# A change to a kernel

A Trainium2 kernel in raw Bass. Each change is traced through the code before it is run; then its result is given, and at the end why.

## The inputs

From the reference program:

~~~python
kernel_name = 'mk_gnn_resnorm_d1_gnn_r8_827ac8'
_drawn_inputs = setup_inputs
def setup_inputs(seed: int=0):
    np.random.seed(seed)
    _w = jnp.asarray
    def _rec_inputs():
        import jax
        import jax.numpy as jnp
        _gk = jax.random.key(seed)
        x = -0.000202 + 1 * jax.random.normal(jax.random.fold_in(_gk, 1), (12500, 64), jnp.float32)
        src = jax.random.randint(jax.random.fold_in(_gk, 2), (200000,), 0, 12500, jnp.int32)
        dst = jnp.minimum((12500 * jax.random.uniform(jax.random.fold_in(_gk, 3), (200000,)) ** 2.0).astype(jnp.int32), 99999)
        _o = jnp.argsort(dst, stable=True)
        src = src[_o]
        dst = dst[_o]
        edge_attr_41 = -0.000138925 + 0.999911 * jax.random.normal(jax.random.fold_in(_gk, 12), (200000, 41), jnp.float32)
        return (x, src, dst, edge_attr_41)
    x, src, dst, edge_attr_41 = _rec_inputs()
    def _L0_gnn_setup():
        import jax, jax.numpy as jnp
        import numpy as np
        N_NODES = 12500
        N_EDGES = 150000
        NODE_F = 64
        EDGE_F = 41
        EPS = 1e-05
        def _bn(x, gamma, beta):
            m = x.mean(axis=0)
            v = x.var(axis=0)
            return gamma * (x - m) * jax.lax.rsqrt(v + EPS) + beta
        key = jax.random.key(seed)
        ks = jax.random.split(key, 12)
        cat = 2 * NODE_F + EDGE_F
        return {'node_feats': jax.random.normal(ks[0], (N_NODES, NODE_F), dtype=jnp.float32), 'edge_feats': jax.random.normal(ks[1], (N_EDGES, EDGE_F), dtype=jnp.float32), 'src': jax.random.randint(ks[2], (N_EDGES,), 0, N_NODES, dtype=jnp.int32), 'dst': jax.random.randint(ks[3], (N_EDGES,), 0, N_NODES, dtype=jnp.int32), 'W1': jax.random.normal(ks[4], (NODE_F, cat), dtype=jnp.float32) / np.sqrt(cat), 'b1': jnp.zeros((NODE_F,), dtype=jnp.float32), 'W2': jax.random.normal(ks[5], (NODE_F, cat), dtype=jnp.float32) / np.sqrt(cat), 'b2': jnp.zeros((NODE_F,), dtype=jnp.float32), 'g1': jnp.ones((NODE_F,), dtype=jnp.float32), 'bt1': jnp.zeros((NODE_F,), dtype=jnp.float32), 'g2': jnp.ones((NODE_F,), dtype=jnp.float32), 'bt2': jnp.zeros((NODE_F,), dtype=jnp.float32), 'g3': jnp.ones((NODE_F,), dtype=jnp.float32), 'bt3': jnp.zeros((NODE_F,), dtype=jnp.float32)}
    _L0_gnn_all = _L0_gnn_setup()
    _L0_gnn_in = {k: v for k, v in _L0_gnn_all.items() if k in ('W1', 'b1', 'W2', 'b2', 'g1', 'bt1', 'g2', 'bt2', 'g3', 'bt3')}
    del _L0_gnn_all
    return {'x': x, 'src': src, 'dst': dst, 'edge_attr_41': edge_attr_41, 'L0_gnn_W1': _L0_gnn_in['W1'], 'L0_gnn_b1': _L0_gnn_in['b1'], 'L0_gnn_W2': _L0_gnn_in['W2'], 'L0_gnn_b2': _L0_gnn_in['b2'], 'L0_gnn_g1': _L0_gnn_in['g1'], 'L0_gnn_bt1': _L0_gnn_in['bt1'], 'L0_gnn_g2': _L0_gnn_in['g2'], 'L0_gnn_bt2': _L0_gnn_in['bt2'], 'L0_gnn_g3': _L0_gnn_in['g3'], 'L0_gnn_bt3': _L0_gnn_in['bt3']}
def setup_inputs(seed=0):
    import zlib
    import numpy as np
    out = dict(_drawn_inputs(seed))
    spreads = {'L0_gnn_b1': (0.0, 2.0),
     'L0_gnn_b2': (0.0, 0.1),
     'L0_gnn_g1': (1.0, 0.6),
     'L0_gnn_bt1': (0.0, 0.8),
     'L0_gnn_g2': (1.0, 0.6),
     'L0_gnn_bt2': (0.0, 2.0),
     'L0_gnn_g3': (1.0, 0.2),
     'L0_gnn_bt3': (0.0, 0.1)}
    factors = {}
    for name, (base, spread) in spreads.items():
        noise = np.random.default_rng([zlib.crc32(name.encode()), seed]).standard_normal(out[name].shape)
        drawn = base * np.exp(spread * noise) if base else spread * noise
        out[name] = jnp.asarray(drawn.astype(out[name].dtype))
    for name, factor in factors.items():
        out[name] = (out[name] * factor).astype(out[name].dtype)
    return out
~~~

## The kernel

This version passes the check below. Parts that the changes do not touch are left out, as marked.

~~~python
import numpy as np
import concourse.bass as bass
from concourse import mybir
from contextlib import ExitStack
F32 = mybir.dt.float32
I32 = mybir.dt.int32
ALU = mybir.AluOpType
ACT = mybir.ActivationFunctionType
AX = mybir.AxisListType
N_NODES, N_EDGES, F, EDGE_F = 12500, 200000, 64, 41
EPS = 1e-5
P = 128
HALF = 512
TILES = HALF // P
GROUPS = N_EDGES // (2 * HALF)
CHUNK = 3
CHUNKS = GROUPS // CHUNK
T_HALF = (N_EDGES - GROUPS * 2 * HALF) // 2
T_P = 80
T_TILES = T_HALF // T_P
HALVES = 2 * GROUPS + 2
MAIN = GROUPS * 2 * HALF
NODE_TILES = -(-N_NODES // P)
N_PAD = NODE_TILES * P
WIN = 84
WINDOWS = -(-N_NODES // WIN)
# ... lines 27 to 32 stand in the diff
PLAIN_MAX = 40.0
class Halves:
    def __init__(self, half, tile):
        self.half, self.tile, self.tiles = half, tile, half // tile
FULL, RAGGED = Halves(HALF, P), Halves(T_HALF, T_P)
def after(eng, sem, count):
    if isinstance(count, int) and count <= 0:
        return
    eng.wait_ge(sem, count)
def rounds(eng, total, slots, body):
    for s in range(slots):
        body(s, s, 0)
    turns = total // slots
    with eng.Fori(1, turns) as i:
        for s in range(slots):
            body(i * slots + s, s, i)
    for s in range(total - turns * slots):
        body(turns * slots + s, s, turns)
class Item:
    def __init__(self, c, slot, turn):
        self.c, self.slot, self.turn = c, slot, turn
        ragged = isinstance(c, int) and c == CHUNKS
        self.size, self.groups = (RAGGED, 1) if ragged else (FULL, CHUNK)
    def cols(self, buf):
        return buf[:] if self.size is FULL else buf[:, 0, 0:self.size.half]
def pipeline(eng, slots, lag, body):
    def step(t, s, turn):
        def back(k):
            c = t - k
            if isinstance(c, int) and not 0 <= c <= CHUNKS:
                return None
            return Item(c, (s - k) % slots, turn + (s - k) // slots)
        body(back)
    turns = CHUNKS // slots
    for t in range(2 * slots):
        step(t, t % slots, t // slots)
    with eng.Fori(2, turns) as i:
        for s in range(slots):
# ... lines 71 to 77 stand in the diff
        def dram(name, shape, dt=F32):
            return nc.dram_tensor(name, shape, dt, kind="Internal").ap()
        q_table = dram("q_table", [N_PAD, F])
        p_table = dram("p_table", [N_PAD, F])
        dst_f = dram("dst_f", [1, N_EDGES])
        base_f = dram("base_f", [1, HALVES])
        base_i = dram("base_i", [1, HALVES], I32)
# ... lines 85 to 88 left out
        def keep(name, shape, dt=F32):
            return ctx.enter_context(nc.sbuf_tensor(name, shape, dt))
        def sem(name):
            return ctx.enter_context(nc.semaphore(name))
# ... lines 93 to 111 left out
        bumps = sem("bumps")
        agg = keep("agg", [P, N_PAD])
        C_SLOTS = 12
        chunks = ctx.enter_context(ExitStack())
        s_all = chunks.enter_context(nc.sbuf_tensor("s_all", [P, C_SLOTS, CHUNK, HALF], F32))
        s_in = [s_all[:, s] for s in range(C_SLOTS)]
        EARLY = 8
        early = [agg[:, n * CHUNK * HALF:(n + 1) * CHUNK * HALF].rearrange("p (k w) -> p k w", k=CHUNK) for n in range(EARLY)]
        stage = ExitStack()
# ... lines 121 to 132 stand in the diff
            d_in = [d_two[s // 2][s % 2 * F:s % 2 * F + 1] for s in range(S)]
            near_one = [sb(f"near_one{s}", [P, TILES, WIN]) for s in range(S)]
            base_all = sb("base_all", [P, HALVES])
            z_sb = [sb(f"z_sb{s}", [P, HALF]) for s in range(S)]
            hot = sb("hot", [WIN, 2, HALF])
            qw_in = sb("qw_in", [WIN, F])
            w_edge = sb("w_edge", [2 * E_ROWS, P])
            w_rows = sb("w_rows", [P, P])
# ... lines 141 to 165 left out
            z_ps = [stage.enter_context(nc.psum_tensor(f"z_ps{s}", [P, HALF], F32)) for s in range(2)]
            xg_ps = [stage.enter_context(nc.psum_tensor(f"xg_ps{s}", [P, HALF], F32)) for s in range(2)]
            d_ps = stage.enter_context(nc.psum_tensor("d_ps", [P, 2, HALF], F32))
            q_ps = [stage.enter_context(nc.psum_tensor(f"q_ps{s}", [P, 4, 2 * F], F32)) for s in range(2)]
            p_ps = [z_ps[s][:].rearrange("p (b w) -> p b w", b=4) for s in range(2)]
            pair = q_ps[0][:, 0, :]
            iota_ps = q_ps[1][:].rearrange("p b w -> p (b w)")[:, 0:WIN]
            tiles_in, tiles_cast, places_made, iota_set, near_made = (
                sem(n) for n in ("tiles_in", "tiles_cast", "places_made", "iota_set", "near_made"))
            near_stored = [sem(f"near_stored{s}") for s in range(S)]
            src_in, dst_in, w_in, w_in2 = sem("src_in"), sem("dst_in"), sem("w_in"), sem("w_in2")
            x_loaded = [sem(f"x_loaded{n}") for n in range(BLOCKS)]
            q_stored = sem("q_stored")
# ... lines 179 to 184 stand in the diff
            q_loaded = [sem(f"q_loaded{s}") for s in range(S)]
            gathered = [sem(f"gathered{s}") for s in range(S)]
            z_stored = [sem(f"z_stored{s}") for s in range(S)]
            idx_ready, turned, xg_ready, dst_spread, hot_ready = (
                sem(n) for n in ("idx_ready", "turned", "xg_ready", "dst_spread", "hot_ready"))
            z_ready, z_copied, z_counted = sem("z_ready"), sem("z_copied"), sem("z_counted")
            z_ahead = sem("z_ahead")
# ... lines 192 to 202 stand in the diff
                sp.dma_start(src_idx[:], src_t).then_inc(src_in, 16)
                sp.dma_start(dst_hi, dst_h).then_inc(dst_in, 16)
                sp.dma_start(dst_ri[:], dst_hr).then_inc(dst_in, 16)
                sp.dma_start(w_q[:], w_dst).then_inc(w_in, 16)
                sp.dma_start(w_rows[:], w_src).then_inc(w_in, 16)
                sp.dma_start(b1_all[:], b1.partition_broadcast(P)).then_inc(w_in, 16)
                for n in range(BLOCKS):
                    sp.dma_start(x_in[n], xt[n]).then_inc(x_loaded[n], 16)
                sp.dma_start(dst_ti, dst_t).then_inc(tiles_in, 16)
                sp.dma_start(dst_tri, dst_r).then_inc(tiles_in, 16)
                sp.dma_start(src_idx_r[:], src_r).then_inc(w_in2, 16)
                sp.dma_start(w_edge[:], w_edges).then_inc(w_in2, 16)
                for n, v in enumerate((g1, bt1, g2, bt2, g3, bt3)):
                    for h in range(2):
                        sp.dma_start(gb[h * F:(h + 1) * F, n:n + 1], v.rearrange("(f a) -> f a", a=1)).then_inc(w_in2, 16)
# ... lines 218 to 220 left out
                sp.dma_start(dst_f[:, MAIN:].rearrange("a (p w) -> (a p) w", p=2), dst_rrf[:, 0, :]).then_inc(bases_out, 16)
# ... lines 222 to 227 left out
                sp.dma_start(base_s[:], base_i).then_inc(bases_in, 16)
                sp.dma_start(reach_row[:], reach).then_inc(bases_in, 16)
                sp.dma_start(base_all[:], base_f.rearrange("a h -> (a h)").partition_broadcast(P)).then_inc(bases_in, 16)
                def fetch_ahead(n):
# ... lines 232 to 248 stand in the diff
                        sp.dma_start(e_in[s][:, 0:size.half], e_ragged).then_inc(loaded[s], 16)
                    sp.dma_start(d_in[s][:, :, 0:size.half],
                                 dst_f[:, bass.ds(g * 2 * HALF, 2 * size.half)].rearrange("a (h w) -> a h w", h=2)).then_inc(loaded[s], 16)
                    if not general:
                        for h in range(2):
                            base = sp.value_load(base_s[:, bass.ds(g * 2 + h, 1)], min_val=0, max_val=N_PAD - WIN)
                            sp.dma_start(q_in[s][:, h, :], q_table[bass.ds(base, WIN), :]).then_inc(q_loaded[s], 16)
                    else:
                        with sp.Fori(0, WINDOWS) as w:
# ... lines 258 to 268 stand in the diff
                    for g in range(GROUPS + 1 - S, GROUPS):
                        store_near(g, g % S)
                    for s in range(S):
                        sp.wait_ge(near_stored[s], 16 * (-(-(GROUPS - s) // S)))
                    sp.wait_ge(z_ahead, 16 * (EARLY + C_SLOTS))
                sp.wait_ge(q_stored, 16 * BLOCKS)
                sp.wait_ge(flag_set, 1)
                spread = sp.value_load(flag[:], min_val=0, max_val=1)
                with sp.If(spread < 1):
                    all_groups(False)
                with sp.Else():
                    all_groups(True)
# ... lines 281 to 291 stand in the diff
                                                  in_offset=bass.IndirectOffsetOnAxis(ap=idx[s][0:size.tile, j:j + 1], axis=0)
                                                  ).then_inc(gathered[s], 16)
                for t in (ident, fold):
                    gp.memset(t[:], 0.0).then_inc(masks, 1)
                gp.memset(ones[:], 1.0).then_inc(made, 1)
                gp.iota(iota_row[:], [[1, WIN]], base=0, channel_multiplier=0, allow_small_or_imprecise_dtypes=True).then_inc(made, 1)
                gp.iota(iota_p[:], [[0, 1]], base=0, channel_multiplier=1, allow_small_or_imprecise_dtypes=True).then_inc(made, 1)
                gp.iota(win_col[:], [[WIN, WINDOWS]], base=0, channel_multiplier=1, allow_small_or_imprecise_dtypes=True).then_inc(made, 1)
                for n, (t, off) in enumerate(((ident, 0), (fold, 0), (fold, -F), (fold, F))):
                    gp.wait_ge(masks, 2 + n)
# ... lines 302 to 315 stand in the diff
                for n in range(BLOCKS):
                    pe.wait_ge(x_loaded[n], 16)
                    for i, part in enumerate(PARTS_OF_BLOCK):
                        after(pe, q_biased, 2 * n + i - 1)
                        for b in range(part.start, part.stop):
                            mm = pe.matmul(q_ps[i][:, b - part.start, :], x_in[n][:, b, :], w_q[:], start=True, stop=True)
                        mm.then_inc(projected, 1)
                        after(pe, p_copied, 2 * n + i - 1)
                        for b in range(part.start, part.stop):
                            mm = pe.matmul(p_ps[i][:, b - part.start, :], x_in[n][:, b, :], w_rows[:], start=True, stop=True)
                        mm.then_inc(p_projected, 1)
                pe.wait_ge(p_copied, 2 * BLOCKS)
                pe.wait_ge(w_in2, 14 * 16)
                pe.wait_ge(made, 4)
                pe.wait_ge(masks, 6)
                def window(s, w, which):
# ... lines 332 to 338 stand in the diff
                    for h in range(2):
                        mm = pe.matmul(d_ps[0:WIN, h, 0:w], ones[s % 2 * F:s % 2 * F + 1, 0:WIN], d_in[s][:, h, 0:w], start=True, stop=True)
                    mm.then_inc(dst_spread, 1)
                    after(pe, z_copied, g - 1)
                    pe.matmul(z_ps[s % 2][:, 0:w], w_edge[:], e_in[s][:, 0:w], start=True, stop=False)
                    if not general:
                        pe.wait_ge(q_loaded[s], 32 * turn + 32)
                        pe.wait_ge(hot_ready, g + 1)
                        window(s, w, lambda h: q_in[s][:, h, :]).then_inc(hot_used, 1)
                    else:
                        pe.sem_inc(bumps, 1)
                        with pe.Fori(0, WINDOWS) as k:
# ... lines 351 to 357 stand in the diff
                    if isinstance(g, int) and g < S:
                        after(pe, xg_ready, g - 1)
                        for t in range(size.tiles):
                            mm = pe.transpose(xg_ps[s % 2][:, t * size.tile:(t + 1) * size.tile], edges(t), eye)
                        mm.then_inc(turned, 1)
# ... lines 363 to 374 stand in the diff
                with pe.If(spread < 1):
                    all_groups(False)
                with pe.Else():
                    pe.sem_inc(win_used, 1)
                    all_groups(True)
            @blk.scalar
            def _(act):
                q_view, p_view = (table.rearrange("(p n b) f -> n p (b f)", p=P, b=2 * PAIRS) for table in (q_table, p_table))
                for n in range(BLOCKS):
                    for i, part in enumerate(PARTS_OF_BLOCK):
                        act.wait_ge(p_projected, 2 * n + i + 1)
                        act.activation(p_out[n][:, part, :], p_ps[i][:, 0:part.stop - part.start, :], ACT.Copy).then_inc(p_copied, 1)
                    act.wait_ge(p_copied, 2 * n + 2)
                    act.dma_start(p_view[n], p_out[n].rearrange("p b f -> p (b f)")).then_inc(p_stored, 16)
# ... lines 389 to 394 left out
                def copy_z(g, s, turn, size):
                    act.wait_ge(z_ready, g + 1)
                    after(act, z_counted, g - S + 1)
                    after(act, z_stored[s], 16 * turn)
                    act.activation(z_sb[s][:, 0:size.half], z_ps[s % 2][:, 0:size.half], ACT.Copy).then_inc(z_copied, 1)
# ... lines 400 to 411 stand in the diff
                act.wait_ge(aggr, 3)
                act.activation(tmp[:, 7:8], tmp[:, 6:7], ACT.Sqrt).then_inc(rooted, 1)
                act.preload_act_table_set("sigmoid_and_others")
            @blk.vector
            def _(v):
                def indices(g, s):
                    v.tensor_copy(idx[s][:], src_idx[:, bass.ds(g, 1), :].rearrange("p a j -> p (a j)")).then_inc(idx_ready, 1)
# ... lines 419 to 429 left out
                for lo in (low, low_r):
                    v.tensor_scalar(lo[:, 0, :], lo[:, 0, :], float(N_PAD - WIN), None, ALU.min).then_inc(prep, 1)
# ... lines 432 to 436 left out
                v.sem_inc(lows, 1)
                for n in range(BLOCKS):
                    for i, part in enumerate(PARTS_OF_BLOCK):
                        pairs = part.stop - part.start
                        v.wait_ge(projected, 2 * n + i + 1)
                        v.tensor_tensor(q_out[n][:, part, :].rearrange("p b (h f) -> p (b h) f", f=F),
                                        q_ps[i][:, 0:pairs, :].rearrange("p b (h f) -> p (b h) f", f=F),
                                        b1_all[:].rearrange("p (a f) -> p a f", a=1).broadcast_to([P, 2 * pairs, F]), ALU.add).then_inc(q_biased, 1)
# ... lines 445 to 447 left out
                v.tensor_scalar(node_col[:], base_all[:], iota_p[:], None, ALU.add).then_inc(prep, 1)
# ... lines 449 to 457 left out
                v.tensor_tensor(rel[:].rearrange("p g (h t) -> p g h t", h=2), dst_tf[:].rearrange("p g (h t) -> p g h t", h=2),
                                base_all[:, 0:2 * GROUPS].rearrange("p (g h a) -> p g h a", h=2, a=1).broadcast_to([P, GROUPS, 2, TILES]),
                                ALU.subtract).then_inc(places_made, 1)
                v.tensor_tensor(rel_r[:].rearrange("p (h t) -> p h t", h=2), dst_rf[:].rearrange("p (h t) -> p h t", h=2),
                                base_all[0:T_P, 2 * GROUPS:].rearrange("p (h a) -> p h a", a=1).broadcast_to([T_P, 2, T_TILES]),
                                ALU.subtract).then_inc(places_made, 1)
                v.wait_ge(places_made, 2)
                v.wait_ge(iota_set, 1)
                def near_of(g, s, turn):
                    shape = [P, TILES, WIN]
                    after(v, near_stored[s], 16 * turn)
# ... lines 469 to 475 stand in the diff
                        for h in range(2):
                            hots = v.tensor_scalar(hot[:, h, 0:size.half], d_ps[0:WIN, h, 0:size.half],
                                                   node_col[0:WIN, bass.ds(g * 2 + h, 1)], None, ALU.is_equal)
                        hots.then_inc(hot_ready, 1)
                    else:
                        v.sem_inc(bumps, 1)
                        with v.Fori(0, WINDOWS) as k:
                            v.wait_ge(win_used, g * WINDOWS + k + 1)
                            for h in range(2):
                                hots = v.tensor_scalar(hot[:, h, 0:size.half], d_ps[0:WIN, h, 0:size.half],
                                                       win_col[0:WIN, bass.ds(k, 1)], None, ALU.is_equal)
# ... lines 487 to 505 stand in the diff
                    v.tensor_scalar(summary[:, 0:1], tmp[:, 10:11], 0.0, float(COUNTED * HALF), ALU.mult, ALU.add).then_inc(summed_up, 1)
                    v.tensor_copy(summary[:, 1:2], tmp[:, 10:11]).then_inc(summed_up, 1)
                    v.tensor_scalar(summary[:, 2:3], tmp[:, 11:12], float(COUNTED * HALF), None, ALU.mult).then_inc(summed_up, 1)
                    for g in range(COUNTED, GROUPS):
                        group(g, g % S, FULL, general, g + S < GROUPS)
                        near_of(g, g % S, g // S)
                        if g + S == GROUPS:
                            v.tensor_copy(idx[g % S][0:T_P, 0:2 * T_TILES], src_idx_r[:]).then_inc(idx_ready, 1)
# ... lines 514 to 526 left out
        with stage:
            def sb(name, shape, dt=F32):
                return stage.enter_context(nc.sbuf_tensor(name, shape, dt))
# ... lines 530 to 533 left out
            z_loaded = [sem(f"z_loaded{s}") for s in range(S)]
            r_loaded, gated, s_counted = sem("r_loaded"), sem("gated"), sem("s_counted")
            aggr, paired, rooted, bn2_steps = sem("aggr2"), sem("paired2"), sem("rooted2"), sem("bn2_steps")
# ... lines 537 to 539 left out
            ones_set, high_steps, high_set, highs = (sem(n) for n in ("ones_set", "high_steps", "high_set", "highs"))
# ... lines 541 to 551 left out
            def _(sp):
                def load(n, c, s, turn):
                    if isinstance(n, int) and n < S:
                        return
                    after(sp, s_counted, EARLY + last_in_slot(n, c) + 1)
                    sp.dma_start(s_in[s], chunk_of(c)).then_inc(z_loaded[s], 16)
# ... lines 558 to 560 left out
            def _(act):
# ... lines 562 to 573 left out
            def _(gp):
# ... lines 575 to 578 left out
            def _(v):
                for n in range(EARLY):
                    v.wait_ge(gated, n + 1)
                    for k in range(CHUNK):
                        ins = v.bn_stats(stats[:, (C_SLOTS + n) * CHUNK + k, :], early[n][:, k, :])
                    ins.then_inc(s_counted, 1)
                def count(n, c, s, turn):
                    v.wait_ge(gated, EARLY + n + 1)
                    for k in range(CHUNK):
                        ins = v.bn_stats(stats[:, bass.ds(c * CHUNK + k, 1), :].rearrange("p a k -> p (a k)"), s_in[s][:, k, :])
# ... lines 589 to 608 left out
            def _(pe):
# ... lines 610 to 614 left out
        with stage:
            def sb(name, shape, dt=F32):
                return stage.enter_context(nc.sbuf_tensor(name, shape, dt))
            H, BATCH = 6, 6
# ... lines 619 to 628 left out
            sum_ps = [stage.enter_context(nc.psum_tensor(f"sum_ps{s}", [P, 512], F32)) for s in range(CHUNK)]
# ... lines 630 to 650 left out
            def _(sp):
# ... lines 652 to 663 left out
            def _(act):
# ... lines 665 to 689 left out
            def _(gp):
# ... lines 691 to 697 left out
            def _(pe):
                def window_sums(m, k, hots):
                    n = m.size
                    for t in range(n.tiles):
                        for h in range(2):
                            mm = pe.matmul(sum_ps[k][h * F:(h + 1) * F, 0:WIN], h_rows[m.slot % 2][0:n.tile, k, t, h * F:(h + 1) * F],
                                           hots[0:n.tile, h * n.tiles + t, :], start=(t == 0), stop=(t == n.tiles - 1))
                    return mm
                def step(back, general):
                    if m := back(2):
                        pe.wait_ge(h_ready, m.c + 1)
                        for k in range(m.groups):
                            after(pe, rows_ready, m.c * CHUNK + k - 3)
                            for t in range(m.size.tiles):
                                mm = pe.transpose(turn_of(m, k)[0:m.size.tile, t, :], h_buf[m.slot % H][:, k, t * m.size.tile:(t + 1) * m.size.tile], ident[:])
# ... lines 713 to 733 left out
            def _(v):
# ... lines 735 to 745 left out
                def add(m, k, h, base):
# ... lines 747 to 765 left out
                def bases_of(m):
                    row = base_c[:, m.c, 0:2 * m.groups]
                    _, bases = nc.values_load_multi_w_load_instructions(
                        row, engines=[mybir.EngineType.DVE], min_val=0, max_val=N_PAD - WIN,
                        skip_runtime_bounds_check_because="the bases are clipped to this range where they are made")
                    return bases
                def all_plain():
# ... lines 773 to 775 left out
                    for t in range(CHUNKS + 4):
                        rows, sums, hots = item(t - 2), item(t - 3), item(t - 1)
# ... lines 778 to 791 left out
                def step_general(back):
# ... lines 793 to 797 left out
                    if m := back(3):
                        part = win_rel[0:m.size.tile, 0:2 * m.size.tiles]
# ... lines 800 to 825 left out
        with stage:
            def sb(name, shape, dt=F32):
                return stage.enter_context(nc.sbuf_tensor(name, shape, dt))
            S, V = 4, 3
# ... lines 830 to 846 left out
            y_ps = [stage.enter_context(nc.psum_tensor(f"y_ps{s}", [P, 512], F32)) for s in range(S)]
# ... lines 848 to 860 left out
            def _(sp):
# ... lines 862 to 867 left out
            def _(gp):
# ... lines 869 to 882 left out
                for n in range(N):
                    part = inv_dev[n % S][:, 0:width(n)]
# ... lines 885 to 891 left out
            def _(pe):
                for n in range(N):
                    after(pe, f_counted, n - S + 1)
                    after(pe, f_copied, n - S + 1)
                    for h in range(2):
                        mm = pe.matmul(y_ps[n % S][h * F:(h + 1) * F, 0:width(n)], fold[:, 0:F],
# ... lines 898 to 918 left out
            def _(act):
# ... lines 920 to 928 left out
                def invert(n):
                    part = inv_dev[n % S][:, 0:width(n)]
# ... lines 931 to 943 left out
            def _(v):
# ... lines 945 to 954 left out
                for n in range(N):
                    part = refine[n % V][:, 0:width(n)]
                    v.wait_ge(inv_squared, n + 1)
                    v.scalar_tensor_tensor(part, var_ps[n % V][:, 0:width(n)], eps[:], part, ALU.add, ALU.mult).then_inc(multiplied, 1)
                    v.scalar_tensor_tensor(y[:, PARTS[n]], y_ps[n % S][:, 0:width(n)], shift[:], inv_dev[n % S][:, 0:width(n)],
                                           ALU.add, ALU.mult).then_inc(divided, 1)
                    v.wait_ge(multiplied, n + 1)
                    v.tensor_scalar(part, part, -0.5, 1.5, ALU.mult, ALU.add).then_inc(refined, 1)
# ... lines 963 to 967 left out
def norm_coefficients(v, stats, counted, count, gamma, beta, coef, tmp, pair, aggr, paired, rooted, steps):
    n = [0]
    def step(ins):
        n[0] += 1
        ins.then_inc(steps, 1)
# ... lines 973 to 975 left out
    v.sem_inc(aggr, 1)
# ... lines 977 to 981 left out
    v.sem_inc(aggr, 1)
    v.wait_ge(paired, 2)
    step(v.tensor_scalar(tmp[:, 6:7], pair[:, 1:2], 0.5, EPS, ALU.mult, ALU.add))
    v.sem_inc(aggr, 1)
# ... lines 986 to 990 left out
def kernel(**inputs):
    import concourse.bacc as bacc
    from concourse.bass_utils import run_bass_kernel_spmd
    a = {k: np.asarray(v) for k, v in inputs.items()}
    x, src, dst, e = a["x"], a["src"], a["dst"], a["edge_attr_41"]
    w1 = a["L0_gnn_W1"]
    x_pad = np.zeros((N_PAD, F), x.dtype)
    x_pad[:N_NODES] = x
    xt = x_pad.reshape(P, BLOCKS, PAIRS, 2, F).transpose(1, 3, 4, 2, 0).reshape(BLOCKS, P, PAIRS, P)
    def by_half(v, width):
        return v.reshape(2, -1, width).transpose(0, 2, 1).reshape(2 * width, -1)
# ... lines 1002 to 1007 stand in the diff
    e_ragged = np.zeros((2, E_ROWS, T_HALF), e.dtype)
    e_ragged[:, :EDGE_F] = e[MAIN:].reshape(2, T_HALF, EDGE_F).transpose(0, 2, 1)
    w_src = np.zeros((2, F, 2, F), w1.dtype)
    w_dst = np.zeros((2, F, 2, F), w1.dtype)
    w_edges = np.zeros((2, E_ROWS, 2, F), w1.dtype)
    for h in range(2):
        w_edges[h, :EDGE_F, h] = w1[:, 2 * F:].T
# ... lines 1015 to 1021 stand in the diff
        "e_main": e_main.reshape(GROUPS, 2 * E_ROWS, HALF), "e_ragged": e_ragged.reshape(2 * E_ROWS, T_HALF),
        "x": x, "w_dst": w_dst.reshape(P, P), "w_src": w_src.reshape(P, P), "w_edges": w_edges.reshape(2 * E_ROWS, P), "b1": a["L0_gnn_b1"],
        "g1": a["L0_gnn_g1"], "bt1": a["L0_gnn_bt1"], "g2": a["L0_gnn_g2"], "bt2": a["L0_gnn_bt2"],
        "g3": a["L0_gnn_g3"], "bt3": a["L0_gnn_bt3"],
    }
    arrays = {k: np.ascontiguousarray(v) for k, v in arrays.items()}
    nc = bacc.Bacc("TRN2", target_bir_lowering=False, num_devices=1)
    args = [nc.dram_tensor(k, v.shape, mybir.dt.from_np(v.dtype), kind="ExternalInput").ap() for k, v in arrays.items()]
# ... lines 1030 to 1033 left out
~~~

## The check

Each version is built for the chip and then run in the instruction-level simulator with its race detector on. The run must end, and the outputs must be finite and agree with the reference within bounds. A version can fail by a data race, a semaphore race, a deadlock, NaN or inf, wrong values, a read of memory that it has not written, or a refusal by the build. The simulator fills memory that was never written with NaN and refuses most reads of bytes that still belong to an earlier tile.

## Change 1, to the kernel above

~~~diff
--- before.py
+++ after.py
@@ -27,6 +27,10 @@
 PAIRS = 7
 BLOCKS = NODE_TILES // (2 * PAIRS)
 PARTS_OF_BLOCK = [slice(0, 4), slice(4, PAIRS)]
+SLOTS = 4
+BY_HAND = P // (2 * SLOTS)
+HAND = range(3, 43)
+PIECES = 16
 E_ROWS = 48
 D_ROWS, D_HALVES = 78, 5
 EXP_CAP = 1e18
@@ -71,7 +75,7 @@
             step(i * slots + s, s, i)
     for t in range(turns * slots, CHUNKS + 1 + lag):
         step(t, t % slots, t // slots)
-def build(nc, xt, x_nodes, src_t, src_r, dst_t, dst_r, dst_h, dst_hr, e_main, e_ragged,
+def build(nc, xt, x_low, x_high, hand_src, x_nodes, src_t, src_r, dst_t, dst_r, dst_h, dst_hr, e_main, e_ragged,
           x, w_dst, w_src, w_edges, b1, g1, bt1, g2, bt2, g3, bt3, out):
     ctx = ExitStack()
     with ctx:
@@ -121,12 +125,16 @@
         with stage:
             def sb(name, shape, dt=F32):
                 return stage.enter_context(nc.sbuf_tensor(name, shape, dt))
-            S = 4
+            S = SLOTS
             src_idx = sb("src_idx", [P, GROUPS, 2 * TILES], I32)
             src_idx_r = sb("src_idx_r", [T_P, 2 * T_TILES], I32)
             idx = [sb(f"idx{s}", [P, 2 * TILES], I32) for s in range(S)]
             rows = [sb(f"rows{s}", [P, TILES, 2, F]) for s in range(S)]
             xg = [sb(f"xg{s}", [P, HALF]) for s in range(2)]
+            low_table = s_all[:].rearrange("p s k w -> p (s k w)")[:, 0:N_PAD]
+            high_table = agg
+            hand_idx = [sb(f"hand_idx{s}", [1, 4 * BY_HAND], I32) for s in range(S)]
+            xh = sb("xh", [P, P])
             e_in = [sb(f"e_in{s}", [2 * E_ROWS, HALF]) for s in range(S)]
             q_in = [sb(f"q_in{s}", [WIN, 2, F]) for s in range(S)]
             d_two = [sb(f"d_two{n}", [F + 1, 2, HALF]) for n in range(S // 2)]
@@ -179,6 +187,8 @@
             projected, q_biased = sem("projected"), sem("q_biased")
             p_projected, p_copied, p_stored = sem("p_projected"), sem("p_copied"), sem("p_stored")
             hot_used = sem("hot_used")
+            tables_in, by_dve, by_act = sem("tables_in"), sem("by_dve"), sem("by_act")
+            hand_loaded = [sem(f"hand_loaded{s}") for s in range(S)]
             dst_cast, lows, bases_out, bases_in, flag_set = (sem(n) for n in ("dst_cast", "lows", "bases_out", "bases_in", "flag_set"))
             made, masks, prep = sem("made"), sem("masks"), sem("prep")
             loaded = [sem(f"loaded{s}") for s in range(S)]
@@ -192,11 +202,39 @@
             win_loaded, win_hot, win_used = sem("win_loaded"), sem("win_hot"), sem("win_used")
             aggr, paired, rooted, bn1_steps = sem("aggr"), sem("paired"), sem("rooted"), sem("bn1_steps")
             R_SLOT, R_TURN = GROUPS % S, GROUPS // S
-            FETCH_AT = GROUPS // S * S - 32
+            FETCH_AT = HAND.stop * S
             COUNTED = GROUPS // S * S - S
             summary = stats[:, COUNTED - 1, 3:6]
             late_stats = stats[:].rearrange("p g k -> p (g k)")[:, COUNTED * 6 - 3:]
             summed_up = sem("summed_up")
+            class Turns:
+                def __init__(self, first, stop, by_hand, before):
+                    self.first, self.stop, self.by_hand, self.before = first, stop, by_hand, before
+                def tiles_by_dma(self, s, size=FULL):
+                    return size.tiles - (1 if self.by_hand and s == S - 1 else 0)
+                def gathered(self, s, turn, size=FULL):
+                    done = self.before[s] + (turn - self.first) * 2 * self.tiles_by_dma(s)
+                    return 16 * (done + 2 * self.tiles_by_dma(s, size))
+                def part(self, s, turn):
+                    return (turn - self.first + 1) * S + s + 1
+            def following(first, stop, by_hand, turns=None):
+                before = [0] * S
+                if turns:
+                    before = [turns.before[s] + (turns.stop - turns.first) * 2 * turns.tiles_by_dma(s) for s in range(S)]
+                return Turns(first, stop, by_hand, before)
+            EARLIER = following(0, HAND.start, False)
+            WITH_HAND = following(HAND.start, HAND.stop, True, EARLIER)
+            LATER = following(HAND.stop, R_TURN, False, WITH_HAND)
+            HAND_DONE = (len(HAND) + 1) * S
+            def all_turns(eng, body, stop=R_TURN):
+                for s in range(S):
+                    body(s, s, 0, EARLIER)
+                for turns in (EARLIER, WITH_HAND, LATER):
+                    if turns.by_hand:
+                        eng.wait_ge(tables_in, 2 * PIECES * 16)
+                    with eng.Fori(max(turns.first, 1), min(turns.stop, stop)) as i:
+                        for s in range(S):
+                            body(i * S + s, s, i, turns)
             blk = stage.enter_context(nc.Block())
             @blk.sync
             def _(sp):
@@ -232,17 +270,36 @@
                     c = C_SLOTS + n
                     for s in range(S):
                         sp.wait_ge(z_stored[s], 16 * (-(-((c + 1) * CHUNK - s) // S)))
+                    sp.wait_ge(by_dve, HAND_DONE)
+                    sp.wait_ge(by_act, HAND_DONE)
                     sp.dma_start(early[n] if n < EARLY else s_in[n - EARLY], chunk_of(c)).then_inc(z_ahead, 16)
                 def store_near(g, s):
                     sp.wait_ge(near_made, g + 1)
                     sp.dma_start(near_mem[bass.ds(g, 1)].rearrange("a p w -> (a p) w"),
                                  near_one[s][:].rearrange("p t n -> p (t n)")).then_inc(near_stored[s], 16)
-                def load(g, s, size, general):
+                def load_tables(n):
+                    if n == 0:
+                        sp.wait_ge(p_stored, 16 * BLOCKS)
+                        sp.wait_ge(places_made, 2)
+                    w = N_PAD // PIECES
+                    for table, x_t in ((low_table, x_low), (high_table, x_high)):
+                        sp.dma_start(table[:, n * w:(n + 1) * w], x_t[:, n * w:(n + 1) * w]).then_inc(tables_in, 16)
+                def load_hand(s, turn):
+                    part = WITH_HAND.part(s, turn)
+                    sp.wait_ge(by_dve, part)
+                    sp.wait_ge(by_act, part)
+                    sp.dma_start(hand_idx[s][:], hand_src[bass.ds(turn, 1), s]).then_inc(hand_loaded[s], 16)
+                def load(g, s, size, general, hand_turn=None):
                     if isinstance(g, int) and FETCH_AT <= g < FETCH_AT + EARLY + C_SLOTS:
                         fetch_ahead(g - FETCH_AT)
+                    if isinstance(g, int) and S <= g < S + PIECES // 2:
+                        load_tables(2 * (g - S))
+                        load_tables(2 * (g - S) + 1)
                     after(sp, z_ready, g - S + 1)
                     if not isinstance(g, int) or g >= S:
                         store_near(g - S, s)
+                    if hand_turn is not None:
+                        load_hand(s, hand_turn)
                     if size is FULL:
                         sp.dma_start(e_in[s][:], e_main[bass.ds(g, 1)].rearrange("a r w -> (a r) w")).then_inc(loaded[s], 16)
                     else:
@@ -258,11 +315,11 @@
                             sp.wait_ge(win_used, g * WINDOWS + w + 1)
                             sp.dma_start(qw_in[:], q_table[bass.ds(w * WIN, WIN), :]).then_inc(win_loaded, 16)
                 def all_groups(general):
-                    for g in range(S):
-                        load(g, g, FULL, general)
-                    with sp.Fori(1, FETCH_AT // S) as i:
+                    for g in range(HAND.start * S):
+                        load(g, g % S, FULL, general)
+                    with sp.Fori(HAND.start, HAND.stop) as i:
                         for s in range(S):
-                            load(i * S + s, s, FULL, general)
+                            load(i * S + s, s, FULL, general, i)
                     for g in range(FETCH_AT, GROUPS):
                         load(g, g % S, FULL, general)
                     load(GROUPS, R_SLOT, RAGGED, general)
@@ -281,11 +338,11 @@
                 sp.nop()
             @blk.gpsimd
             def _(gp):
-                def gather(g, s, size, table):
+                def gather(g, s, size, table, tiles):
                     gp.wait_ge(idx_ready, g + 1)
                     after(gp, z_ready, g - S + 1)
                     gp.sem_inc(bumps, 1)
-                    for t in range(size.tiles):
+                    for t in range(tiles):
                         for h in range(2):
                             j = h * size.tiles + t
                             gp.indirect_dma_start(out=rows[s][0:size.tile, t, h, :], out_offset=None, in_=table,
@@ -302,14 +359,15 @@
                     gp.affine_select(out=t[:], in_=t[:], compare_op=ALU.not_equal, fill=1.0, base=off,
                                      pattern=[[-1, P]], channel_multiplier=1).then_inc(masks, 1)
                 for g in range(S):
-                    gather(g, g, FULL, x)
+                    gather(g, g, FULL, x, TILES)
                 gp.wait_ge(p_stored, 16 * BLOCKS)
-                with gp.Fori(1, R_TURN) as i:
-                    for s in range(S):
-                        gather(i * S + s, s, FULL, p_table)
+                for turns in (EARLIER, WITH_HAND, LATER):
+                    with gp.Fori(max(turns.first, 1), turns.stop) as i:
+                        for s in range(S):
+                            gather(i * S + s, s, FULL, p_table, turns.tiles_by_dma(s))
                 for g in range(R_TURN * S, GROUPS):
-                    gather(g, g % S, FULL, p_table)
-                gather(GROUPS, R_SLOT, RAGGED, p_table)
+                    gather(g, g % S, FULL, p_table, TILES)
+                gather(GROUPS, R_SLOT, RAGGED, p_table, T_TILES)
             @blk.tensor
             def _(pe):
                 pe.wait_ge(w_in, 48)
@@ -332,7 +390,7 @@
                     for h in range(2):
                         mm = pe.matmul(z_ps[s % 2][h * F:(h + 1) * F, 0:w], which(h), hot[:, h, 0:w], start=False, stop=False)
                     return mm
-                def group(g, s, turn, size, general):
+                def group(g, s, turn, turns, size, general):
                     w = size.half
                     pe.wait_ge(loaded[s], 32 * turn + 32)
                     after(pe, hot_ready, g)
@@ -351,7 +409,7 @@
                             pe.wait_ge(win_loaded, (g * WINDOWS + k + 1) * 16)
                             pe.wait_ge(win_hot, g * WINDOWS + k + 1)
                             window(s, w, lambda h: qw_in[:]).then_inc(win_used, 1)
-                    pe.wait_ge(gathered[s], turn * 2 * TILES * 16 + 2 * size.tiles * 16)
+                    pe.wait_ge(gathered[s], turns.gathered(s, turn, size))
                     def edges(t):
                         return rows[s][0:size.tile, t, :, :].rearrange("p h f -> p (h f)")
                     eye = ident[0:size.tile, 0:size.tile]
@@ -363,12 +421,19 @@
                         pe.wait_ge(xg_ready, g + 1)
                         mm = pe.matmul(z_ps[s % 2][:, 0:w], w_rows[:], xg[s % 2][:, 0:w], start=False, stop=True)
                     else:
-                        for t in range(size.tiles):
+                        by_dma = turns.tiles_by_dma(s, size)
+                        for t in range(by_dma):
                             mm = pe.matmul(z_ps[s % 2][:, t * size.tile:(t + 1) * size.tile], edges(t), eye, start=False, stop=(t == size.tiles - 1))
+                        if by_dma < size.tiles:
+                            pe.wait_ge(by_dve, turns.part(s, turn) + S)
+                            pe.wait_ge(by_act, turns.part(s, turn) + S)
+                            mm = pe.matmul(z_ps[s % 2][:, by_dma * P:], w_rows[:], xh[:], start=False, stop=True)
                     mm.then_inc(z_ready, 1)
                 def all_groups(general):
-                    rounds(pe, GROUPS, S, lambda g, s, turn: group(g, s, turn, FULL, general))
-                    group(GROUPS, R_SLOT, R_TURN, RAGGED, general)
+                    all_turns(pe, lambda g, s, turn, turns: group(g, s, turn, turns, FULL, general))
+                    for g in range(R_TURN * S, GROUPS):
+                        group(g, g % S, R_TURN, LATER, FULL, general)
+                    group(GROUPS, R_SLOT, R_TURN, LATER, RAGGED, general)
                     pair_sums(pe, fold, tmp, pair, aggr, paired)
                 pe.wait_ge(flag_set, 1)
                 spread = pe.value_load(flag[:], min_val=0, max_val=1)
@@ -400,12 +465,27 @@
                     act.wait_ge(z_copied, g + 1)
                     to = edge_mem[bass.ds(g, 1)].rearrange("a p w -> (a p) w") if size is FULL else edge_mem_r
                     act.dma_start(to, z_sb[s][:, 0:size.half]).then_inc(z_stored[s], 16)
-                def rows_and_z(g, s, turn, size):
+                def gather_by_hand(s, turn):
+                    act.wait_ge(hand_loaded[s], 16 * (turn - HAND.start + 1))
+                    _, places = nc.values_load_multi_w_load_instructions(
+                        hand_idx[s][:, 2 * BY_HAND:], engines=[mybir.EngineType.Activation], min_val=0, max_val=N_NODES - 1,
+                        skip_runtime_bounds_check_because="src holds rows of x")
+                    for j in range(BY_HAND):
+                        col = (2 * s + 1) * BY_HAND + j
+                        ins = act.activation(xh[:, col:col + 1], low_table[:, bass.ds(places[2 * j], 1)], ACT.Identity,
+                                             bias=high_table[:, bass.ds(places[2 * j + 1], 1)])
+                    ins.then_inc(by_act, 1)
+                def rows_and_z(g, s, turn, turns, size):
                     if isinstance(g, int) and g < S:
                         copy_rows(g, s, size)
+                    if turns.by_hand:
+                        gather_by_hand(s, turn)
                     copy_z(g, s, turn, size)
-                rounds(act, GROUPS, S, lambda g, s, turn: rows_and_z(g, s, turn, FULL))
-                rows_and_z(GROUPS, R_SLOT, R_TURN, RAGGED)
+                act.sem_inc(by_act, S)
+                all_turns(act, lambda g, s, turn, turns: rows_and_z(g, s, turn, turns, FULL))
+                for g in range(R_TURN * S, GROUPS):
+                    rows_and_z(g, g % S, R_TURN, LATER, FULL)
+                rows_and_z(GROUPS, R_SLOT, R_TURN, LATER, RAGGED)
                 act.preload_act_table_set("sqrt_and_others")
                 for s in range(S):
                     act.wait_ge(z_stored[s], 16 * (GROUPS // S + (s <= R_SLOT)))
@@ -469,7 +549,17 @@
                     v.tensor_tensor(near_one[s][:], iota_ps.rearrange("p (a n) -> p a n", a=1).broadcast_to(shape),
                                     rel[:, bass.ds(g, 1), 0:TILES].rearrange("p a (t n) -> p (a t) n", n=1).broadcast_to(shape),
                                     ALU.is_equal).then_inc(near_made, 1)
-                def group(g, s, size, general, more):
+                def gather_by_hand(s, turn):
+                    v.wait_ge(hand_loaded[s], 16 * (turn - HAND.start + 1))
+                    _, places = nc.values_load_multi_w_load_instructions(
+                        hand_idx[s][:, 0:2 * BY_HAND], engines=[mybir.EngineType.DVE], min_val=0, max_val=N_NODES - 1,
+                        skip_runtime_bounds_check_because="src holds rows of x")
+                    for j in range(BY_HAND):
+                        col = 2 * s * BY_HAND + j
+                        ins = v.tensor_tensor(xh[:, col:col + 1], low_table[:, bass.ds(places[2 * j], 1)],
+                                              high_table[:, bass.ds(places[2 * j + 1], 1)], ALU.add)
+                    ins.then_inc(by_dve, 1)
+                def group(g, s, size, general, more, hand_turn=None):
                     v.wait_ge(dst_spread, g + 1)
                     if not general:
                         after(v, hot_used, g)
@@ -487,19 +577,19 @@
                             hots.then_inc(win_hot, 1)
                         v.wait_ge(win_hot, g * WINDOWS + WINDOWS)
                         v.sem_inc(hot_ready, 1)
+                    if hand_turn is not None:
+                        gather_by_hand(s, hand_turn)
                     if more:
                         v.wait_ge(z_ready, g + 1)
                         indices(g + S, s)
                     v.wait_ge(z_copied, g + 1)
                     v.bn_stats(stats[:, bass.ds(g, 1), :].rearrange("p a k -> p (a k)"), z_sb[s][:, 0:size.half]).then_inc(z_counted, 1)
                 def all_groups(general):
-                    for g in range(S):
-                        group(g, g, FULL, general, True)
-                        near_of(g, g, 0)
-                    with v.Fori(1, GROUPS // S - 1) as i:
-                        for s in range(S):
-                            group(i * S + s, s, FULL, general, True)
-                            near_of(i * S + s, s, i)
+                    def full(g, s, turn, turns):
+                        group(g, s, FULL, general, True, turn if turns.by_hand else None)
+                        near_of(g, s, turn)
+                    v.sem_inc(by_dve, S)
+                    all_turns(v, full, GROUPS // S - 1)
                     v.wait_ge(z_counted, COUNTED)
                     v.bn_aggr(tmp[:, 10:12], stats[:, 0:COUNTED, :]).then_inc(summed_up, 1)
                     v.wait_ge(summed_up, 1)
@@ -1002,6 +1092,11 @@
     def by_tile(v):
         return v[:MAIN].reshape(GROUPS, 2, TILES, P).transpose(3, 0, 1, 2), v[MAIN:].reshape(2, T_TILES, T_P).transpose(2, 0, 1)
     src_t, src_r = by_tile(src)
+    by_hand = src[:MAIN].reshape(GROUPS, 2, TILES, P)[SLOTS - 1:GROUPS // SLOTS * SLOTS:SLOTS, :, TILES - 1]
+    hand_src = by_hand.transpose(0, 2, 1).reshape(-1, SLOTS, 4 * BY_HAND)
+    x_low, x_high = np.zeros((P, N_PAD), x.dtype), np.zeros((P, N_PAD), x.dtype)
+    x_low[:F, :N_NODES] = x.T
+    x_high[F:, :N_NODES] = x.T
     dst_t, dst_r = by_tile(dst)
     e_main = np.zeros((GROUPS, 2, E_ROWS, HALF), e.dtype)
     e_main[:, :, :EDGE_F] = e[:MAIN].reshape(GROUPS, 2, HALF, EDGE_F).transpose(0, 1, 3, 2)
@@ -1015,7 +1110,7 @@
         w_src[h, :, h] = w1[:, :F].T
         w_dst[h, :, h] = w1[:, F:2 * F].T
     arrays = {
-        "xt": xt, "x_nodes": by_half(x, F),
+        "xt": xt, "x_low": x_low, "x_high": x_high, "hand_src": hand_src, "x_nodes": by_half(x, F),
         "src_t": src_t.reshape(P, GROUPS, 2 * TILES), "src_r": src_r.reshape(T_P, 2 * T_TILES),
         "dst_t": dst_t.reshape(P, GROUPS, 2 * TILES), "dst_r": dst_r.reshape(T_P, 2 * T_TILES), "dst_h": dst[:MAIN].reshape(D_ROWS, D_HALVES, HALF),
         "dst_hr": dst[MAIN:].reshape(2, 1, T_HALF),
~~~

### Trace

1. Hunks in order.
- Constants: SLOTS 4, BY_HAND 128/8 = 16, HAND range(3, 43), PIECES 16.
- `build` gains x_low, x_high, hand_src.
- New `low_table` (alias of s_all), `high_table` (agg), hand_idx[4], xh.
- New semaphores tables_in, by_dve, by_act, hand_loaded[4].
- FETCH_AT changes; `Turns` and `all_turns` are added.
- SP: `load_tables`, `load_hand`, two waits in `fetch_ahead`, new loop bounds.
- gpsimd: one tile fewer in slot 3 of the hand turns.
- PE: gathered counts, a w_rows × xh matmul.
- ACT and DVE: `gather_by_hand`.
- Host: the new arrays.

2. Constants. GROUPS = 195, R_TURN = 48, R_SLOT = 3, FETCH_AT = 43·4 = 172, COUNTED = 188. The fetches run at g = 172..191, all below 195, so all EARLY + C_SLOTS = 20 occur and `z_ahead` reaches 320. The largest chunk is 31, which needs 96 groups stored; these are long issued by g = 191.

3. Shapes. N_PAD = 98·128 = 12544, and s_all holds 12·3·512 = 18432 columns per partition, so the slice fits. agg has exactly 12544. Sixteen pieces of 784 cover it. hand_src is src at groups 3, 7, .., 191, tile 3: (48, 2, 128), transposed to (48, 128, 2), reshaped to (48, 4, 64). One slot holds 32 (h0, h1) pairs; the first 32 integers go to DVE and the rest to ACT. DVE columns start at 32s and ACT columns at 32s + 16, matching edge order; after s = 3 all 128 columns are written. The array order matches `build`'s arguments.

4. Values. x_low has x in rows 0–63 and zeros below; x_high the reverse. The sum in a column is x[src h0] over x[src h1], the layout `xg` has for `w_rows` in the first four groups. The other tiles use p_table, already projected, through `edges(t)` and the identity. Thus z_ps[:, 384:512] gets the right 128 columns. `start=False` adds to what the w_edge matmul began over the full width; `stop=True` comes last, and the Trainium skill says last_mm has no effect on the hardware.

5. Are the tables loaded over live data? s_all and agg serve as staging, in lines left out. `load_tables(0)` waits for `p_stored` 16·BLOCKS and `places_made` 2; SP has earlier waited for `q_stored` and `flag_set`. p_stored covers p_copied, so the projections' reads of x_in are done. Could `rel` or `node_col`, read by every group, lie in those buffers? In the old code the fetches from g = 160 overwrote all of s_all and agg columns 0..12287 while groups up to 195 still read both; rel needs 1560 columns and node_col 392, more than the 256 left. They lie elsewhere. Exact aliases are not printed, but the visible producers and readers are covered.

6. Table arrival. Loads g = 4..11 issue n = 0..15, two tables each: 32·16 = 512. `eng.wait_ge(tables_in, 2 * PIECES * 16)` is the full total, so no partial count can meet it. PE, ACT and DVE run turns 1 and 2 first and SP does not wait for turn 3 before g = 11, so nothing is circular.

7. gathered counts. EARLIER: 8 DMAs per turn and slot; first hand turn starts from 24. Slot 3, turn 3: 24 + 6 = 30, matching the three tiles × two halves issued. Turn 42: 24 + 240 = 264. LATER turn 43: 264 + 8. Ragged at turn 48, slot 3: 264 + 40 + 4. Slots 0..2: 344 before LATER. gpsimd runs Fori(1,3), (3,43), (43,48), then 192..194 and the ragged group, so increments agree. Tile 3 of rows[3] is unread in hand turns.

8. by_dve and by_act. Each starts with S = 4. Turn 3: SP needs 1..4, met at once. DVE's four gathers bring 5..8; PE at slot 3 needs part 4 + 4 = 8. Turn 4, slot 0: SP needs 5, the previous gather from hand_idx[0], by both engines, so the index row is not overwritten under its readers. Turn 42, slot 3: PE needs 160 + 4 = 164 = HAND_DONE. The increment sits on the sixteenth operation; ACT and DVE are strict FIFO per the skill. hand_loaded waits run 16, 32, .., 640; one DMA is in flight per slot.

9. Is xh overwritten while PE reads it? At turn 4, slot 0 (g = 16), DVE has passed group 15, whose `more` arm waits `z_ready` 16; that increment is on the matmul reading xh in group 15. ACT's copy_z(15) waits the same value. The last-to-first slot passage is the same in every turn. DVE stops `all_turns` at turn 47, past every hand turn, with `more` always True. This reuse is ordered.

10. Deadlock. At g = 15 PE issues dst_spread and matmuls, then waits for the gathers. DVE passes dst_spread and hot, then needs hand_loaded[3], sent in load(15), which waits only for z_ready 12, near_made 12 and gathers of the prior turn. ACT gathers after copy_z(14), whose z_ready 15 is earlier PE work. No cycle. At load(172), SP waits for 164, the gathers of group 171; everything 171 needs, `near_stored` for near_of(170) included, was issued by load(171). It stalls but proceeds.

11. Overwriting the tables by `fetch_ahead`: both HAND_DONE waits come before its DMA, and they cover every read; the readers waited for tables_in, so DMA after DMA is ordered too.

12. Operands. `tensor_tensor` has two SBUF inputs both starting at partition 0, in one quadrant. The activation's bias is a [128,1] fp32 column at a register offset; the skill allows per-partition pointer operands, and DVE pointer scalars here already take `bass.ds`. Identity is a cheap filler function. Each call holds 32 loaded values, against six in `bases_of`; the register limit is not stated. Space grows by 4·256 + 512 bytes per partition, and seven semaphores are added; the totals cannot be formed.

13. Loop bounds. PE and ACT cover turns 0..47, then 192..194, then ragged, as before. DVE covers groups 0..187, which is COUNTED. SP covers 0..11, 12..171, 172..194, ragged.

14. Weighing. No printed line gives a fault. The riskiest new access is the rewrite of xh in slot 0 of the next turn, closed by `v.wait_ge(z_ready, g + 1)` and copy_z's z_ready wait. What is left is a build limit on registers, or an alias in the lines left out. A pass is the forecast.

Verdict before the run: it passes the check (chance of passing: 78 in 100).

### Result

The version deadlocked.

~~~text
DeadlockException: Deadlock detected!
simulate(): machine quiescent with 5 timeline(s) still parked — deadlock:
  Core 0: SP waits for DVE, DVE waits for PE, PE waits for SP.
  The program has branches, so an instruction said to be still to come may never run.
  Core 0: SP is stuck at I-551 (EventSemaphore, just before kernel.py:291): by_dve (Sem129) is 4 and must be >= 5. DVE I-6538 (TensorTensor, kernel.py:559) would add 1, but comes 38 instructions after I-6318, where DVE is stuck; 8 more instructions would add to it.
  Core 0: DVE is stuck at I-6318 (EventSemaphore, just before kernel.py:567): dst_spread (Sem162) is 12 and must be >= 13. PE I-3884 (Matmult, kernel.py:398) would add 1, but comes 2 instructions after I-3881, where PE is stuck; 31 more instructions would add to it.
  Core 0: PE is stuck at I-3881 (RegisterAlu, just before kernel.py:398): loaded0 (Sem143) is 96 and must be >= 128. SP I-561 (DMACopy, kernel.py:304) would add 16, but comes 4 instructions after I-551, where SP is stuck; 33 more instructions would add to it.
  Core 0: ACT is stuck at I-5039 (TensorLoad, kernel.py:470): hand_loaded0 (Sem131) is 0 and must be >= 16. SP I-556 (DMACopy, kernel.py:291) would add 16, but comes 2 instructions after I-551, where SP is stuck; 1 more instruction would add to it.
  Core 0: PL is stuck at I-3222 (RegisterAlu, just before kernel.py:348): idx_ready (Sem159) is 16 and must be >= 17. DVE I-6548 (TensorCopy, kernel.py:498) would add 1, but comes 40 instructions after I-6318, where DVE is stuck; 31 more instructions would add to it.
~~~

## Trying a fix

SP stops in load(12), turn 3 and slot 0: loaded0 is 96, the three loads of turns 0 to 2, and PE needs 128. SP's by_dve wait asks 5 and finds 4, the start given by `v.sem_inc(by_dve, S)`. `part` in `Turns` gives (3 - 3 + 1) * 4 + 0 + 1 = 5, the count after that very gather; step 8 took it for 1. The gather needs the index row that SP has not sent, so ACT holds hand_loaded0 at 0, and DVE waits for dst_spread 13 behind PE. PL waits behind DVE. The repair must count only the turn before. Dropping the added turn in `part` gives SP 1 there, and PE's `+ S` then gives 8 in slot 3 rather than 12, so one line mends both readers.

~~~diff
--- before.py
+++ after.py
@@ -217,5 +217,5 @@
                     return 16 * (done + 2 * self.tiles_by_dma(s, size))
                 def part(self, s, turn):
-                    return (turn - self.first + 1) * S + s + 1
+                    return (turn - self.first) * S + s + 1
             def following(first, stop, by_hand, turns=None):
                 before = [0] * S
~~~

SP then asks 1 to 4 in turn 3, which the starting count of 4 meets, and 5 in turn 4, which the first gather supplies. PE asks 8 in group 15, the start and four gathers, and HAND_DONE 164 is still the last count. No space or semaphore is added. The hand turns have not run yet, so a race or wrong values there could still show. Chance of passing: 76 in 100.

The patched version passed the check.

The run confirms that the patched line lets every hand turn finish and that no second fault shows in the check; the patched version was not run on a chip. The patch cures the fault: it lowers SP's and PE's waits by one turn of S and keeps `hand_idx` and `xh` ordered. It gives up no part of the change, and both printed readers of `part` are mended by it. The words above that "ACT holds hand_loaded0 at 0" are wrong: the load that SP has not sent keeps it at 0, and ACT only waits on it.

## Why change 1 failed

By semaphore arithmetic, the wait before a slot is refilled may ask only for increments that can arrive without that refill. Here the seed stands for the turn before the first, and SP asked for one turn more, which includes the gather that the refill feeds. The waits of the earlier kernel keep this with `g - S + 1`. PE's last demand, 168 at turn 42, also exceeded the 164 that ever arrive. A chip would hang too: the Trainium skill's hang-debugging page names unsatisfiable semaphore waits as a cause.

The trace in hindsight. Step 8 is false where it says "Turn 3: SP needs 1..4, met at once": the printed formula asks 5 to 8 for slots 0 to 3. Its other figures for the waits of SP and PE follow the repaired formula too: PE at turn 3, slot 3 needs 12, not 8, SP at turn 4, slot 0 needs 9, not 5, and PE at turn 42, slot 3 needs 168, not 164. Computing `WITH_HAND.part(0, 3)` against the seed `S` would have shown the stop.

Step 10 inherits the error. "No cycle" rests on load(15) needing only "gathers of the prior turn", whereas load(12), the first hand load, already waits for its own gather. Step 14's "No printed line gives a fault" is false for the same reason.

Step 9's reuse of `xh` was not reached in the failing run; the patched version reaches it and passes. The gathered counts of step 7 and the HAND_DONE total of 164 stand.

To carry over. When a producer's semaphore is seeded and a slot-reuse wait uses a computed index, put the first turn's real numbers into the printed formula and compare with the seed plus what can arrive without that refill, then compare the last consumer's demand with the total ever added.
